# A change to a kernel

A Trainium2 kernel in raw Bass. Each change is traced through the code before it is run; then its result is given, and at the end why.

## The inputs

From the reference program:

~~~python
kernel_name = 'mk_sandwich_d1_jaxref_r8_a1e629'
~~~

The reference program's inputs, by name, type and shape:

~~~text
L0_attn_x: float32 [4, 256, 256]
L0_attn_Wq: float32 [256, 256]
L0_attn_Wk: float32 [256, 256]
L0_attn_Wv: float32 [256, 256]
L0_attn_Wo: float32 [256, 256]
L0_ffn_ln1_w: float32 [256]
L0_ffn_ln2_w: float32 [256]
L0_ffn_Wq: float32 [256, 4096]
L0_ffn_Wk: float32 [256, 512]
L0_ffn_Wv: float32 [256, 512]
L0_ffn_Wo: float32 [4096, 256]
L0_ffn_Wr: float32 [256, 32]
L0_ffn_expert_bias: float32 [32]
L0_ffn_Wg: float32 [32, 256, 128]
L0_ffn_Wu: float32 [32, 256, 128]
L0_ffn_Wd: float32 [32, 128, 256]
L0_ffn_Wsg: float32 [256, 128]
L0_ffn_Wsu: float32 [256, 128]
L0_ffn_Wsd: float32 [128, 256]
~~~

## The kernel

This version passes the check below. Parts that the changes do not touch are left out, as marked.

~~~python
from contextlib import ExitStack
import numpy as np
import concourse.bass as bass
from concourse import mybir
F32 = mybir.dt.float32
F32R = mybir.dt.float32r
BF16 = mybir.dt.bfloat16
ALU = mybir.AluOpType
ACT = mybir.ActivationFunctionType
AX = mybir.AxisListType.X
PART = 128
NB, SEQ, D = 4, 256, 256
NC = D // PART
NTT = SEQ // PART
NT = NB * NTT
SLOT = 2 * NC * SEQ
EPS = 1e-5
# ... lines 18 to 24 left out
KV, DH = 4, 128
# ... lines 26 to 31 left out
NE, TOPK, FF = 32, 8, 128
EW = 2 * NC * FF + D
def wait(eng, sem, value):
    if isinstance(value, int) and value <= 0:
        return
    eng.wait_ge(sem, value)
def three(nc, out, w_hi, w_lo, m_hi, m_lo, start, stop, skip=False):
    nc.tensor.matmul(out, w_lo, m_hi, start=start, stop=False, skip_group_check=skip)
    nc.tensor.matmul(out, w_hi, m_lo, start=False, stop=False, skip_group_check=skip)
    return nc.tensor.matmul(out, w_hi, m_hi, start=False, stop=stop, skip_group_check=skip)
class Machine:
    def __init__(self, nc, ctx):
        self.nc = nc
        self.ctx = ctx
        self.tag = ""
    def sb(self, name, shape, dt=F32, ctx=None):
        return (ctx or self.ctx).enter_context(self.nc.sbuf_tensor(self.tag + name, shape, dt))
# ... lines 49 to 127 stand in the diff
        for c in range(NC):
            scale = 1.0 if self.weight is None else self.weight[:, c:c + 1]
            last = nc.vector.scalar_tensor_tensor(
# ... lines 131 to 136 stand in the diff
    with ExitStack() as ctx:
        w_nat = m.sb("w_nat", [PART, 4, NC, D], ctx=ctx)
        norm = Norm(m, ctx, "ln_x")
# ... lines 140 to 146 stand in the diff
        def w_bank(i):
            return (m.qt_ps, m.pj_ps)[i % 2][:].rearrange("p (c n) -> p c n", c=NC)
        def w_slot(i, part):
# ... lines 150 to 156 left out
        def _(sp):
            x = dram["x"].rearrange("b (t p) d -> p (b t) d", p=PART)
            for t in range(NT):
                sp.dma_start(m.x[:, t, :], x[:, t, :]).then_inc(x_loaded[t], 16)
            sp.dma_start(m.rope[:], dram["rope"]).then_inc(tables_loaded, 16)
            for i, name in enumerate(("ln1_w", "ln2_w")):
                sp.dma_start(m.lnw[:, i, :], dram[name].rearrange("(c p) -> p c", p=PART),
                             allow_slow_non_contiguous=True).then_inc(tables_loaded, 16)
            for dst, src in group_weights(m, dram, 0):
                sp.dma_start(dst, src).then_inc(tables_loaded, 16)
            sp.wait_ge(tables_loaded, 16 * (3 + W_DMAS))
        @block.gpsimd
        def _(pool):
            for buf in (m.ident, m.ident16, m.mask):
                nc.gpsimd.memset(buf[:], 0.0).then_inc(zeroed, 1)
            pool.wait_ge(zeroed, 3)
            for buf in (m.ident, m.ident16):
                nc.gpsimd.affine_select(out=buf[:], in_=buf[:], compare_op=ALU.not_equal, fill=1.0,
                                        base=0, pattern=[[-1, PART]],
                                        channel_multiplier=1).then_inc(const_ready, 1)
            nc.gpsimd.affine_select(out=m.mask[:], in_=m.mask[:], compare_op=ALU.is_ge, fill=NEG,
# ... lines 178 to 229 stand in the diff
    LATE_NEXT = False
    QUERIES_LATE = None
    POOL_NORMALISES = False
    def __init__(self, m, ctx, tag):
        self.m, self.ctx = m, ctx
        m.tag = tag
        sb, sem = self.sb, self.sem
# ... lines 237 to 241 left out
        self.sums = sb("sums", [PART, PAIRS, 2 * NTT])
# ... lines 243 to 266 left out
    def sb(self, name, shape, dt=F32):
        return self.m.sb(name, shape, dt, ctx=self.ctx)
    def sem(self, name):
        return self.m.sem(name, ctx=self.ctx)
    COPIED = 3
    def src(self, it, part, c, t):
        at = part * NC * SEQ + c * SEQ + t * PART
# ... lines 274 to 280 left out
    def pe_scores(self, pe, it, p, P):
# ... lines 282 to 284 left out
        for h in range(2):
            wait(pe, self.exp_done, 2 * P - 1 + h)
            for t in range(NTT):
                lo, width = t * PART, (t + 1) * PART
# ... lines 289 to 302 left out
    def stage(self, it, p, lag):
        P = PAIRS * it + p - lag
        if isinstance(P, int) and not 0 <= P < PAIRS * self.ITS:
            return None
        return it + (p - lag) // PAIRS, (p - lag) % PAIRS, P
# ... lines 308 to 337 left out
    def act_exp(self, act, p, P):
        nc, m = self.m.nc, self.m
        wait(act, self.pt_full, P - PAIRS + 1)
        for h in range(2):
            wait(act, self.max_ready, 2 * P + 1 + h)
            for t in range(NTT):
                lo, width = t * PART, (t + 1) * PART
                k = 2 * h + t
                last = nc.scalar.activation(self.prob[:, p, h, lo:lo + width],
                                            m.s_ps[:, h, lo:lo + width], ACT.Exp,
                                            bias=self.negmax[:, p % 2, t, h:h + 1],
                                            accum_out=self.sums[:, p, k:k + 1])
            last.then_inc(self.exp_done, 1)
    def act_prob_t(self, act, p, P):
        wait(act, self.pt_full, P + 1)
        wait(act, self.pv_done, P - 1)
        self.m.nc.scalar.activation(self.prob_t[:, p % 2, 0, :], self.m.pt_ps[:, 0:2 * PCOLS],
                                    ACT.Copy).then_inc(self.pt_hi, 1)
# ... lines 356 to 376 left out
    def dve_max(self, dve, p, P):
        nc, m = self.m.nc, self.m
        wait(dve, self.exp_done, 2 * P - 2)
        for h in range(2):
            wait(dve, self.s_full, 2 * P + 1 + h)
            for t in range(NTT):
                lo, width = t * PART, (t + 1) * PART
# ... lines 384 to 386 left out
    def dve_normalise(self, dve, p, P):
# ... lines 388 to 393 left out
        for h in range(2):
            for t in range(NTT):
                lo, width = t * PART, (t + 1) * PART
# ... lines 397 to 400 left out
    def pool_normalise(self, pool, p, P):
        wait(pool, self.rsum_ready, P + 1)
        rsum = self.rsum[:, p, :].rearrange("p (h t) -> p h t", h=2)
        for t in range(NTT):
            lo, width = t * PART, (t + 1) * PART
            rows = self.prob[:, p, :, lo:lo + width]
# ... lines 407 to 446 left out
        for first, last in middles:
# ... lines 448 to 455 left out
class AttentionA(Attention):
# ... lines 457 to 461 left out
    def __init__(self, m, ctx):
        super().__init__(m, ctx, "a_")
        sb, sem = self.sb, self.sem
        rest = m.b_w[:, 2 * B_W:4 * B_W]
        def place(n, pattern, **sizes):
            nonlocal rest
            rest, taken = rest[:, n:], rest[:, 0:n]
            return taken.rearrange(pattern, **sizes)
        self.v = place(2 * NTT * HPI * PART, "p (a t h n) -> p a t h n", a=2, t=NTT, h=HPI)
        self.q_stack = place(NTT * HPI * PART, "p (t n) -> p t n", t=NTT)
        self.k_stack = place(NTT * HPI * STACK, "p (t n) -> p t n", t=NTT)
        self.kt = place(2 * PAIRS * SEQ, "p n -> p n")
        self.v_row = sb("v_row", [PART, 2 * NTT * HPI * A_DH])
        self.ot = sb("ot", [PART, 2, SEQ], F32R)
        self.w_raw_hi = sem("w_raw_hi")
        self.stack_hi = sem("stack_hi")
        self.stack_ready = sem("stack_ready")
# ... lines 479 to 488 left out
        at = part * 2 * NC * A_QKV + c * A_QKV
# ... lines 490 to 527 left out
        at = h * SEQ + t * PART
# ... lines 529 to 553 left out
        at = (it % 2) * D
# ... lines 555 to 603 left out
    def act_weights(self, act, it):
        pass
# ... lines 606 to 612 left out
    def act_unit(self, act, it, u):
# ... lines 614 to 616 left out
        if u < NTT:
            wait(act, self.qt_full, PAIRS * it)
            wait(act, self.unit_free, self.UNITS * it)
            q, k, _, qs, ks = self.stack_views(u)
# ... lines 621 to 643 left out
    def build(self, dram):
        nc, m = self.m.nc, self.m
        middles = ((2, self.ITS - 1),)
        block = self.ctx.enter_context(nc.Block())
        @block.sync
        def _(sp):
            def load(it, b):
                if not isinstance(it, int):
                    sp.wait_ge(self.unit_full, self.UNITS * (it - 1) + NTT)
                sp.dma_start(self.src_t[:].bitcast(F32), self.m.act_t[:, bass.ds(b * SLOT, SLOT)].bitcast(F32),
                             ).then_inc(self.src_loaded, 16)
            load(self.COPIED, 1)
            with sp.Fori(2, NB) as b:
                load(2 * b, b)
                load(2 * b + 1, b)
            sp.wait_ge(self.src_loaded, 16 * (self.ITS - self.COPIED))
        @block.gpsimd
        def _(pool):
            for q in range(4):
                pool.wait_ge(self.w_raw_hi, q + 1)
                at = slice(q * WQUART, (q + 1) * WQUART)
                nc.gpsimd.tensor_tensor(m.b_w[:, B_W:2 * B_W][:, at], m.b_w_raw[:, at],
                                        m.b_w[:, at].bitcast(F32), ALU.subtract)
            self.run(pool, self.slot_pool, middles)
        @block.tensor
        def _(pe):
            for u in range(NTT):
                self.pe_unit(pe, 0, u)
            self.pe_queries_t(pe, 0, 0, 0)
            for u in range(NTT, self.UNITS):
                self.pe_unit(pe, 0, u)
            self.run(pe, self.slot_pe, middles)
        @block.scalar
        def _(act):
            def split_weights(q):
                at = slice(q * WQUART, (q + 1) * WQUART)
                nc.scalar.activation(m.b_w[:, at], m.b_w_raw[:, at], ACT.Copy).then_inc(self.w_raw_hi, 1)
            for u in range(NTT):
                split_weights(u)
                self.act_unit(act, 0, u)
            self.act_queries(act, 0, 0, 0)
            for u in range(NTT, self.UNITS):
                split_weights(u)
                self.act_unit(act, 0, u)
            self.run(act, self.slot_act, middles)
        @block.vector
        def _(dve):
            for u in range(self.UNITS):
                self.dve_unit(dve, 0, u)
            self.run(dve, self.slot_dve, middles)
# ... lines 694 to 704 left out
class AttentionB(Attention):
# ... lines 706 to 712 left out
    def __init__(self, m, ctx):
        super().__init__(m, ctx, "b_")
        sb, sem = self.sb, self.sem
# ... lines 716 to 725 left out
        self.w_loaded = sem("w_loaded")
        self.w_hi = sem("w_hi")
# ... lines 728 to 786 left out
        at = h * SEQ + t * PART
# ... lines 788 to 800 left out
        last = three(nc, later, self.v[:, 0, 1, :], self.v[:, 1, 1, :], tail(0), tail(1), False, True)
# ... lines 802 to 845 left out
    def dve_queries(self, dve, it, p, P):
        wait(dve, self.qt_hi, P + 1)
        self.m.nc.vector.tensor_tensor(self.qt[:, p % 2, 1, :], self.m.qt_ps[:],
                                       self.qt[:, p % 2, 0, :].bitcast(F32),
                                       ALU.subtract).then_inc(self.qt_ready, 1)
    def act_unit(self, act, it, u):
        nc, m = self.m.nc, self.m
        wait(act, self.unit_full, self.UNITS * it + u + 1)
        if u == self.KT:
            wait(act, self.s_full, 2 * PAIRS * (it - 1))
            nc.scalar.activation(self.keys(it, 0, SEQ), m.pj_ps[:, 0:SEQ],
                                 ACT.Copy).then_inc(self.kt_hi, 1)
# ... lines 858 to 861 left out
        if u in self.KV_OF:
            wait(act, self.v_ready, it - 1)
            nc.scalar.activation(self.values(it, self.KV_OF[u], 1), m.pj_ps[:, DH:2 * DH],
                                 ACT.Copy).then_inc(self.v_raw, 1)
        nc.scalar.activation(self.raw[:, self.ROT[u] % 2, 0:n], m.pj_ps[:, 0:n],
                             ACT.Copy).then_inc(self.raw_ready, 1)
        act.wait_ge(self.raw_ready, r + 1)
        act.sem_inc(self.unit_free, 1)
    def dve_unit(self, dve, it, u):
        nc, m = self.m.nc, self.m
        if u == self.KT:
            wait(dve, self.kt_hi, it + 1)
            nc.vector.tensor_tensor(self.keys(it, 1, SEQ), m.pj_ps[:, 0:SEQ],
                                    self.keys(it, 0, SEQ).bitcast(F32),
                                    ALU.subtract).then_inc(self.kt_ready, 1)
# ... lines 877 to 882 left out
        out, x, factor = self.rotation(u, self.cos_part, 0)
        nc.vector.tensor_tensor(out, x, factor, ALU.mult).then_inc(self.cos_ready, 1)
    def rotation(self, u, product, kind):
# ... lines 886 to 891 left out
        factor = self.m.rope[:, table + kind, t, :].rearrange("p (a d) -> p a d", a=2)
        factor = factor.unsqueeze(1).to_broadcast([PART, heads, 2, DH // 2])
        x = halves(self.raw)
        return halves(product), x[:, :, ::-1, :] if kind else x, factor
    def pool_unit(self, pool, it, u):
# ... lines 897 to 903 left out
        out, x, factor = self.rotation(u, self.sin_part, 1)
        nc.gpsimd.tensor_tensor(out, x, factor, ALU.mult).then_inc(self.sin_ready, 1)
# ... lines 906 to 915 left out
        nc.gpsimd.tensor_tensor(out, self.cos_part[:, par, 0:n], self.sin_part[:, par, 0:n],
                                ALU.add).then_inc(self.rotated, 1)
# ... lines 918 to 923 left out
    def act_weights(self, act, it):
        if not self.more_weights(it):
            return
        wait(act, self.w_loaded, 16 * W_DMAS * (it // NB + 1))
        wait(act, self.w_done, PAIRS * (it - 2))
        self.m.nc.scalar.activation(self.quarter(it, 0), self.quarter(it), ACT.Copy).then_inc(self.w_hi, 1)
    def slot_pool(self, pool, it, p, units=True):
# ... lines 931 to 935 left out
        if p == PAIRS - 2 and self.more_weights(it):
            wait(pool, self.w_hi, it + 1)
            self.m.nc.gpsimd.tensor_tensor(self.quarter(it, 1), self.quarter(it),
                                           self.quarter(it, 0).bitcast(F32),
                                           ALU.subtract).then_inc(self.w_ready, 1)
    def more_weights(self, it):
        return it < B_ITS - NB if isinstance(it, int) else self.splitting
    def build(self, dram):
        nc, m = self.m.nc, self.m
        middles = ((2, self.ITS - NB), (self.ITS - NB, self.ITS - 1))
        block = self.ctx.enter_context(nc.Block())
        @block.sync
        def _(sp):
            def load_weights(g):
                wait(sp, self.w_ready, 4 * g)
                for dst, src in group_weights(m, dram, g):
                    sp.dma_start(dst, src).then_inc(self.w_loaded, 16)
            def load_batch(it, b):
                if not (isinstance(it, int) and it == self.COPIED):
                    sp.wait_ge(self.unit_full, self.UNITS * it)
# ... lines 956 to 967 left out
            sp.wait_ge(self.src_loaded, 16 * (self.ITS - self.COPIED))
        @block.gpsimd
        def _(pool):
            pool.sem_inc(self.w_ready, 4)
            for u in range(self.UNITS):
                self.pool_unit(pool, 0, u)
            self.run(pool, self.slot_pool, middles)
        @block.tensor
        def _(pe):
            for u in range(self.UNITS):
                self.pe_unit(pe, 0, u)
            self.pe_queries_t(pe, 0, 0, 0)
            self.run(pe, self.slot_pe, middles)
        @block.scalar
        def _(act):
            for u in range(self.UNITS):
                self.act_unit(act, 0, u)
            self.act_queries(act, 0, 0, 0)
            self.run(act, self.slot_act, middles)
        @block.vector
        def _(dve):
            for u in range(self.UNITS):
                self.dve_unit(dve, 0, u)
            self.dve_queries(dve, 0, 0, 0)
            self.run(dve, self.slot_dve, middles)
def join(m):
# ... lines 994 to 1051 stand in the diff
    half = NT * PART // 2
    steps = 2 * (NE + 1)
    with ExitStack() as ctx:
        sb = lambda name, shape, dt=F32: m.sb(name, shape, dt, ctx=ctx)
        sem = lambda name: m.sem(name, ctx=ctx)
        wr_raw = sb("wr_raw", [PART, NC, NE])
        wr = sb("wr", [PART, 2, NC, NE], F32R)
        bias = sb("bias", [PART, NE])
        score = sb("score", [PART, NT, NE])
        biased = sb("biased", [PART, NT, NE])
        best = sb("best", [PART, NT, TOPK])
        struck = sb("struck", [PART, NT, NE])
        gate = sb("gate", [PART, NT, NE])
        gsum = sb("gsum", [PART, NT])
        gate_t = sb("gate_t", [NE, NT * PART])
        w_raw = [sb(f"w_raw{i}", [PART, EW]) for i in range(2)]
        w = [sb(f"w{i}", [PART, 2, EW], F32R) for i in range(2)]
        share = [sb(f"share{i}", [PART, NT * PART]) for i in range(2)]
        silu = [sb(f"silu{i}", [PART, half]) for i in range(2)]
# ... lines 1071 to 1076 stand in the diff
        gates_ready = sem("gates_ready")
        gate_turned, gate_copied, gate_out = sem("gate_turned"), sem("gate_copied"), sem("gate_out")
        w_loaded = [sem(f"w_loaded{i}") for i in range(2)]
# ... lines 1080 to 1085 left out
        scaled_done = sem("scaled_done")
        hidden_done = sem("hidden_done")
# ... lines 1088 to 1094 stand in the diff
        act_b = m.act_t[:].rearrange("p (b n) -> p b n", b=NB)
        UP = 2 * NC * FF
        def tokens(part, c, t):
            at = part * NC * SEQ + c * SEQ + (t % NTT) * PART
            return act_b[:, t // NTT, at:at + PART]
        def half_tokens(part, c, n):
            at = part * NC * SEQ + c * SEQ
            return act_b[:, NB // 2 * n:NB // 2 * (n + 1), at:at + SEQ]
        def loads(e, par):
            raw = w_raw[par][:]
            gu_view = raw[:, 0:UP].rearrange("p (j c i) -> p j c i", j=2, c=NC)
            if isinstance(e, int) and e == 0:
                src = [dram[n].rearrange("(c p) i -> p c i", p=PART) for n in ("wsg", "wsu")]
                down = dram["wsd"]
            else:
                src = [dram[n][bass.ds(e - 1, 1), :, :].rearrange("e (c p) i -> p (e c) i", p=PART)
# ... lines 1111 to 1113 left out
        block = ctx.enter_context(nc.Block())
        @block.sync
        def _(sp):
            def load(e, par):
                wait(sp, dn_ready, e - 1)
                for dst, src in loads(e, par):
                    sp.dma_start(dst, src).then_inc(w_loaded[par], 16)
            def load_share(e, par):
                wait(sp, scaled_done, 2 * (e - 1))
                row = dram["gates"][bass.ds(e - 1, 1), :].to_broadcast([PART, NT * PART])
                sp.dma_start(share[par][:], row).then_inc(share_loaded[par], 16)
            load(0, 0)
            load(1, 1)
            sp.wait_ge(gate_copied, 1)
            sp.dma_start(dram["gates"], gate_t[:]).then_inc(gate_out, 16)
            sp.wait_ge(gate_out, 16)
            load_share(1, 1)
            load(2, 0)
            with sp.Fori(0, NE // 2 - 1) as j:
                for k in range(2):
                    load_share(2 * j + 2 + k, k)
# ... lines 1135 to 1145 stand in the diff
                wait(pe, up_ready, e + 1)
            wait(pe, hidden_done, H - 1)
            for j in range(2):
                for c in range(NC):
                    at = (j * NC + c) * FF
                    last = three(nc, gu[n][j], w[par][:, 0, at:at + FF], w[par][:, 1, at:at + FF],
                                 half_tokens(0, c, n), half_tokens(1, c, n), c == 0, c == NC - 1)
            last.then_inc(gu_full, 1)
        def pe_down(pe, e, n, par, first=False, end=False):
# ... lines 1155 to 1157 left out
            for t in range(NT // 2):
                last = three(nc, sums[:, n * (NT // 2) + t, :],
                             hid[n][:, 0, t * PART:(t + 1) * PART], hid[n][:, 1, t * PART:(t + 1) * PART],
                             w[par][:, 0, UP:EW], w[par][:, 1, UP:EW],
                             first and t % 2 == 0, end and t % 2 == 1, skip=True)
# ... lines 1163 to 1174 stand in the diff
            pe.wait_ge(gates_ready, 1)
            for t in range(NT):
                last = nc.tensor.transpose(m.banks[0:NE, 4 + t // 4, (t % 4) * PART:(t % 4 + 1) * PART],
                                           gate[:, t, :], m.ident[:])
# ... lines 1179 to 1193 left out
        def act_split_up(act, e, par, k):
            wait(act, w_loaded[par], 16 * 3 * (k + 1))
            wait(act, gu_full, 2 * (e - 1))
            nc.scalar.activation(w[par][:, 0, 0:UP], w_raw[par][:, 0:UP], ACT.Copy).then_inc(up_hi, 1)
        def act_split_down(act, e, par):
            wait(act, down_done, 2 * (e - 1))
            nc.scalar.activation(w[par][:, 0, UP:EW], w_raw[par][:, UP:EW], ACT.Copy).then_inc(dn_hi, 1)
        def act_silu(act, e, n):
# ... lines 1202 to 1204 left out
            nc.scalar.activation(silu[n][:], gu[n][0], ACT.Silu).then_inc(silu_done, 1)
        def act_hidden(act, e, n):
            H = 2 * e + n
            wait(act, hidden_done, H + 1)
            wait(act, down_done, H - 1)
            nc.scalar.activation(hid[n][:, 0, :], hidden[n][:], ACT.Copy).then_inc(hid_hi, 1)
        def act_expert(act, e, par, k):
# ... lines 1212 to 1214 left out
            if k is not None:
# ... lines 1216 to 1218 left out
        @block.scalar
        def _(act):
# ... lines 1221 to 1230 stand in the diff
            act_split_up(act, 1, 1, 0)
            act_silu(act, 0, 0)
            act_silu(act, 0, 1)
            act.wait_ge(gate_turned, 1)
            for i in range(2):
                last = nc.scalar.activation(gate_t[:, i * half:(i + 1) * half], m.banks[0:NE, 4 + i, :],
                                            ACT.Copy)
            last.then_inc(gate_copied, 1)
            act_hidden(act, 0, 0)
            with act.Fori(0, NE // 2 - 1) as j:
                for k in range(2):
                    act_expert(act, 2 * j + 1 + k, 1 - k, j + 1)
# ... lines 1243 to 1249 stand in the diff
                                    w[par][:, 0, 0:UP].bitcast(F32), ALU.subtract).then_inc(up_ready, 1)
        def pool_split_down(pool, e, par):
            wait(pool, dn_hi, e + 1)
            nc.gpsimd.tensor_tensor(w[par][:, 1, UP:EW], w_raw[par][:, UP:EW],
                                    w[par][:, 0, UP:EW].bitcast(F32), ALU.subtract).then_inc(dn_ready, 1)
        def pool_scale(pool, e, n, par):
# ... lines 1256 to 1258 left out
            nc.gpsimd.tensor_tensor(scaled[n][:], silu[n][:], share[par][:, n * half:(n + 1) * half],
                                    ALU.mult).then_inc(scaled_done, 1)
# ... lines 1261 to 1268 left out
        def _(pool):
            nc.gpsimd.memset(share[0][:], 1.0).then_inc(ones_ready, 1)
            pool_split_up(pool, 0, 0)
            pool_split_down(pool, 0, 0)
            pool.wait_ge(ones_ready, 1)
            pool_scale(pool, 0, 0, 0)
            pool_split_up(pool, 1, 1)
            pool_scale(pool, 0, 1, 0)
            with pool.Fori(0, NE // 2 - 1) as j:
                for k in range(2):
# ... lines 1279 to 1284 stand in the diff
            wait(dve, hid_ready, H - 1)
            nc.vector.tensor_tensor(hidden[n][:], gu[n][1], scaled[n][:], ALU.mult).then_inc(hidden_done, 1)
        def dve_split(dve, e, n):
            H = 2 * e + n
            wait(dve, hid_hi, H + 1)
            nc.vector.tensor_tensor(hid[n][:, 1, :], hidden[n][:], hid[n][:, 0, :].bitcast(F32),
                                    ALU.subtract).then_inc(hid_ready, 1)
# ... lines 1292 to 1296 left out
        def dve_route(dve):
            n = [0]
            def link(instruction):
                n[0] += 1
                instruction.then_inc(route, 1)
                return n[0]
# ... lines 1303 to 1314 left out
            at = link(nc.vector.tensor_tensor(gate[:], gate[:], score[:], ALU.mult))
            dve.wait_ge(route, at)
            at = link(nc.vector.reduce_sum(gsum[:], gate[:], AX))
            dve.wait_ge(route, at)
            at = link(nc.vector.reciprocal(gsum[:], gsum[:]))
            dve.wait_ge(route, at)
            nc.vector.tensor_tensor(gate[:], gate[:], gsum[:].unsqueeze(2).to_broadcast([PART, NT, NE]),
# ... lines 1322 to 1330 stand in the diff
            dve_split(dve, 0, 0)
# ... lines 1332 to 1347 stand in the diff
        m.banks = ctx.enter_context(nc.psum_tensor("banks", [PART, 8, 512], F32))
        m.s_ps = m.banks[:, 0:2, :]
        m.pt_ps = m.banks[:, 2:4, :].rearrange("p k n -> p (k n)")
        m.qt_ps, m.pj_ps, m.o_ps, m.y_ps = (m.banks[:, 4 + i, :] for i in range(4))
        m.ident = m.sb("ident", [PART, PART])
# ... lines 1353 to 1355 left out
        m.lnw = m.sb("lnw", [PART, 2, NC])
        m.x = m.sb("x", [PART, NT, D])
        m.acc = m.sb("acc", [PART, NT * D])
        m.act_t = m.sb("act_t", [PART, NB * SLOT], F32R)
# ... lines 1360 to 1362 left out
        with ExitStack() as early:
# ... lines 1364 to 1366 left out
            prepare(m, dram)
            with ExitStack() as stage:
                AttentionA(m, stage).build(dram)
            join(m)
        with ExitStack() as stage:
            AttentionB(m, stage).build(dram)
        weights.close()
# ... lines 1374 to 1380 stand in the diff
    "a_wo": "L0_attn_Wo", "ln1_w": "L0_ffn_ln1_w", "ln2_w": "L0_ffn_ln2_w", "b_wq": "L0_ffn_Wq",
    "b_wk": "L0_ffn_Wk", "b_wv": "L0_ffn_Wv", "b_wo": "L0_ffn_Wo", "wr": "L0_ffn_Wr",
# ... lines 1383 to 1392 left out
def kernel(**inputs):
# ... lines 1394 to 1396 left out
    arrays, dram = {}, {}
    for name, source in _NAMES.items():
        a = np.ascontiguousarray(inputs[source])
        arrays["in_" + name] = a
        dram[name] = nc.dram_tensor("in_" + name, a.shape, F32, kind="ExternalInput").ap()
    arrays["rope"] = rope_tables()
    dram["rope"] = nc.dram_tensor("rope", arrays["rope"].shape, F32, kind="ExternalInput").ap()
    dram["gates"] = nc.dram_tensor("gates", (NE, NT * PART), F32, kind="Internal").ap()
    dram["out"] = nc.dram_tensor("out", (NB, SEQ, D), F32, kind="ExternalOutput").ap()
# ... lines 1406 to 1408 left out
~~~

## The check

Each version is built for the chip and then run in the instruction-level simulator with its race detector on. The run must end, and the outputs must be finite and agree with the reference within bounds. A version can fail by a data race, a semaphore race, a deadlock, NaN or inf, wrong values, a read of memory that it has not written, or a refusal by the build. The simulator fills memory that was never written with NaN and refuses most reads of bytes that still belong to an earlier tile.

## Change 1, to the kernel above

~~~diff
--- before.py
+++ after.py
@@ -49,79 +49,102 @@
     def sem(self, name, ctx=None):
         return (ctx or self.ctx).enter_context(self.nc.semaphore(self.tag + name))
 class Norm:
-    def __init__(self, m, ctx, name, rms=False):
-        self.m, self.rms = m, rms
+    LN = (0,)
+    RMS = (2,)
+    LN_AND_RMS = (0, 1)
+    def __init__(self, m, ctx, name, kinds=LN):
+        self.m, self.kinds = m, kinds
+        K = len(kinds)
         self.stats = m.sb(name + "_stats", [PART, NT, 6], ctx=ctx)
         self.mv = m.sb(name + "_mv", [PART, NT, 2], ctx=ctx)
-        self.den = m.sb(name + "_den", [PART, NT], ctx=ctx)
-        self.rstd = m.sb(name + "_rstd", [PART, NT], ctx=ctx)
+        self.den = m.sb(name + "_den", [PART, K, NT], ctx=ctx)
+        self.factor = m.sb(name + "_factor", [PART, K, NT], ctx=ctx)
+        self.shift = m.sb(name + "_shift", [PART, K, NT], ctx=ctx)
         self.step = m.sem(name + "_step", ctx=ctx)
+        self.steps = 0
         self.var_ready = m.sem(name + "_var_ready", ctx=ctx)
         self.root_ready = m.sem(name + "_root_ready", ctx=ctx)
-    def vector(self, dve, tile, arrived=None):
+        self.ready = m.sem(name + "_ready", ctx=ctx)
+    def link(self, instruction):
+        self.steps += 1
+        instruction.then_inc(self.step, 1)
+        return self.steps
+    def moments(self, dve, b, tile, arrived=None):
         nc = self.m.nc
-        for t in range(NT):
+        lo, hi = NTT * b, NTT * (b + 1)
+        mean, var = self.mv[:, lo:hi, 0], self.mv[:, lo:hi, 1]
+        for t in range(lo, hi):
             if arrived:
                 arrived(t)
-            nc.vector.bn_stats(self.stats[:, t, :], tile(t)).then_inc(self.step, 1)
-        for t in range(NT):
-            dve.wait_ge(self.step, t + 1)
-            nc.vector.bn_aggr(self.mv[:, t, :], self.stats[:, t, :]).then_inc(self.step, 1)
-        n = 2 * NT
-        dve.wait_ge(self.step, n)
-        var = self.mv[:, :, 1]
-        if self.rms:
-            nc.vector.tensor_tensor(self.den[:], self.mv[:, :, 0], self.mv[:, :, 0],
-                                    ALU.mult).then_inc(self.step, 1)
-            dve.wait_ge(self.step, n + 1)
-            nc.vector.tensor_tensor(self.rstd[:], self.den[:], var, ALU.add).then_inc(self.step, 1)
-            dve.wait_ge(self.step, n + 2)
-            var = self.rstd[:]
-            n += 2
-        nc.vector.tensor_scalar(self.den[:], var, EPS, None, ALU.add).then_inc(self.var_ready, 1)
-        dve.wait_ge(self.root_ready, 1)
-        nc.vector.reciprocal(self.rstd[:], self.den[:]).then_inc(self.step, 1)
-        dve.wait_ge(self.step, n + 1)
-    def scalar(self, act):
-        act.wait_ge(self.var_ready, 1)
-        self.m.nc.scalar.activation(self.den[:], self.den[:], ACT.Sqrt).then_inc(self.root_ready, 1)
-    def apply(self, out, src, t):
-        r = self.rstd[:, t:t + 1]
-        if self.rms:
-            return self.m.nc.vector.tensor_scalar(out, src, r, None, ALU.mult)
-        return self.m.nc.vector.tensor_scalar(out, src, self.mv[:, t, 0:1], r, ALU.subtract, ALU.mult)
+            at = self.link(nc.vector.bn_stats(self.stats[:, t, :], tile(t)))
+        for t in range(lo, hi):
+            dve.wait_ge(self.step, at - (hi - 1 - t))
+            last = self.link(nc.vector.bn_aggr(self.mv[:, t, :], self.stats[:, t, :]))
+        dve.wait_ge(self.step, last)
+        for i, kind in enumerate(self.kinds):
+            den = self.den[:, i, lo:hi]
+            if kind == 0:
+                last = nc.vector.tensor_scalar(den, var, EPS, None, ALU.add)
+            elif kind == 1:
+                last = nc.vector.tensor_scalar(den, var, 1.0 + EPS, EPS * EPS, ALU.mult, ALU.add)
+            else:
+                at = self.link(nc.vector.tensor_tensor(self.factor[:, i, lo:hi], mean, mean, ALU.mult))
+                dve.wait_ge(self.step, at)
+                last = nc.vector.scalar_tensor_tensor(out=den, in0=self.factor[:, i, lo:hi], scalar=EPS,
+                                                      in1=var, op0=ALU.add, op1=ALU.add)
+        last.then_inc(self.var_ready, 1)
+    def roots(self, act, b):
+        den = self.den[:, :, NTT * b:NTT * (b + 1)]
+        act.wait_ge(self.var_ready, b + 1)
+        self.m.nc.scalar.activation(den, den, ACT.Sqrt).then_inc(self.root_ready, 1)
+    def factors(self, dve, b):
+        nc = self.m.nc
+        lo, hi = NTT * b, NTT * (b + 1)
+        dve.wait_ge(self.root_ready, b + 1)
+        at = self.link(nc.vector.reciprocal(self.factor[:, :, lo:hi], self.den[:, :, lo:hi]))
+        dve.wait_ge(self.step, at)
+        for i in range(len(self.kinds)):
+            last = nc.vector.scalar_tensor_tensor(
+                out=self.shift[:, i, lo:hi], in0=self.mv[:, lo:hi, 0], scalar=-1.0,
+                in1=self.factor[:, i, lo:hi], op0=ALU.mult, op1=ALU.mult)
+        last.then_inc(self.ready, 1)
+    def apply(self, act, out, src, t, i=0):
+        factor = self.factor[:, i, t:t + 1]
+        if t % NTT == 0:
+            act.wait_ge(self.ready, t // NTT + 1)
+        if self.kinds[i] == 2:
+            return self.m.nc.scalar.activation(out, src, ACT.Copy, scale=factor)
+        return self.m.nc.scalar.activation(out, src, ACT.Identity, scale=factor,
+                                           bias=self.shift[:, i, t:t + 1])
 class Turn:
-    def __init__(self, m, ctx, name, src, dst, weight=None):
-        self.m, self.src, self.dst, self.weight = m, src, dst, weight
+    def __init__(self, m, ctx, name, src, dst, first_bank=0, weight=None):
+        self.m, self.src, self.dst, self.weight, self.first_bank = m, src, dst, weight, first_bank
         self.rows_ready = m.sem(name + "_rows_ready", ctx=ctx)
         self.turned = m.sem(name + "_turned", ctx=ctx)
         self.hi_done = m.sem(name + "_hi_done", ctx=ctx)
         self.lo_done = m.sem(name + "_lo_done", ctx=ctx)
     def bank(self, b):
-        return self.m.s_ps[:, b % 2, :].rearrange("p (c t) -> p c t", c=NC)
+        return self.m.banks[:, self.first_bank + b, :].rearrange("p (c t) -> p c t", c=NC)
     def slot(self, b, part, c):
         at = b * SLOT + part * NC * SEQ + c * SEQ
         return self.dst[:, at:at + SEQ]
-    def tensor(self, pe):
+    def tensor(self, pe, b):
         nc = self.m.nc
-        for b in range(NB):
-            wait(pe, self.rows_ready, NTT * (b + 1))
-            wait(pe, self.lo_done, b - 1)
-            for t in range(NTT):
-                for c in range(NC):
-                    last = nc.tensor.transpose(self.bank(b)[:, c, t * PART:(t + 1) * PART],
-                                               self.src[:, NTT * b + t, c * PART:(c + 1) * PART],
-                                               self.m.ident[:])
-            last.then_inc(self.turned, 1)
-    def scalar(self, act):
+        pe.wait_ge(self.rows_ready, b + 1)
+        for t in range(NTT):
+            for c in range(NC):
+                last = nc.tensor.transpose(self.bank(b)[:, c, t * PART:(t + 1) * PART],
+                                           self.src[:, NTT * b + t, c * PART:(c + 1) * PART],
+                                           self.m.ident[:])
+        last.then_inc(self.turned, 1)
+    def scalar(self, act, b):
         nc = self.m.nc
-        for b in range(NB):
-            act.wait_ge(self.turned, b + 1)
-            for c in range(NC):
-                scale = 1.0 if self.weight is None else self.weight[:, c:c + 1]
-                last = nc.scalar.activation(self.slot(b, 0, c), self.bank(b)[:, c, :], ACT.Copy,
-                                            scale=scale)
-            last.then_inc(self.hi_done, 1)
+        act.wait_ge(self.turned, b + 1)
+        for c in range(NC):
+            scale = 1.0 if self.weight is None else self.weight[:, c:c + 1]
+            last = nc.scalar.activation(self.slot(b, 0, c), self.bank(b)[:, c, :], ACT.Copy,
+                                        scale=scale)
+        last.then_inc(self.hi_done, 1)
     def vector(self, dve, b):
         nc = self.m.nc
         dve.wait_ge(self.hi_done, b + 1)
@@ -131,6 +154,11 @@
                 out=self.slot(b, 1, c), in0=self.bank(b)[:, c, :], scalar=scale,
                 in1=self.slot(b, 0, c).bitcast(F32), op0=ALU.mult, op1=ALU.subtract)
         last.then_inc(self.lo_done, 1)
+def pipeline(stages):
+    for s in range(NB + max(lag for lag, _ in stages)):
+        for lag, stage in stages:
+            if 0 <= s - lag < NB:
+                stage(s - lag)
 def prepare(m, dram):
     nc = m.nc
     m.tag = "pre_"
@@ -140,7 +168,8 @@
         turn = Turn(m, ctx, "x", m.rows, m.act_t)
         sem = lambda name: m.sem(name, ctx=ctx)
         x_loaded = [sem(f"x_loaded{t}") for t in range(NT)]
-        w_loaded, tables_loaded = sem("w_loaded"), sem("tables_loaded")
+        w_loaded = [sem(f"w_loaded{i}") for i in range(4)]
+        tables_loaded = sem("tables_loaded")
         zeroed, const_ready = sem("zeroed"), sem("const_ready")
         w_turned, w_hi, w_lo = sem("w_turned"), sem("w_hi"), sem("w_lo")
         block = ctx.enter_context(nc.Block())
@@ -178,52 +207,56 @@
                                     base=0, pattern=[[-1, PART]],
                                     channel_multiplier=1).then_inc(const_ready, 1)
             nc.gpsimd.memset(m.b_w[:, 2 * B_W:4 * B_W].bitcast(F32), 0.0)
+            nc.gpsimd.memset(m.acc[:], 0.0)
+        def pe_weights(pe, i):
+            if i == 0:
+                pe.wait_ge(const_ready, 3)
+            pe.wait_ge(w_loaded[i], 16)
+            wait(pe, w_lo, i - 1)
+            for r in range(NC):
+                for c in range(NC):
+                    last = nc.tensor.transpose(w_bank(i)[:, c, r * PART:(r + 1) * PART],
+                                               w_nat[:, i, r, c * PART:(c + 1) * PART], m.ident[:])
+            last.then_inc(w_turned, 1)
         @block.tensor
         def _(pe):
-            pe.wait_ge(const_ready, 3)
-            for i in range(4):
-                pe.wait_ge(w_loaded, 64)
-                wait(pe, w_lo, i - 1)
-                for r in range(NC):
-                    for c in range(NC):
-                        last = nc.tensor.transpose(w_bank(i)[:, c, r * PART:(r + 1) * PART],
-                                                   w_nat[:, i, r, c * PART:(c + 1) * PART], m.ident[:])
-                last.then_inc(w_turned, 1)
-            turn.tensor(pe)
+            pipeline(((0, lambda i: pe_weights(pe, i)), (1, lambda b: turn.tensor(pe, b))))
         def w_views(i, part):
             src = w_bank(i)
             if i < 3:
                 src = src.rearrange("p c (g n) -> p c g n", g=2)
             return w_slot(i, part), src
         w_scale = [float(A_DH) ** -0.5, 1.0, 1.0, 1.0]
+        def act_weights(act, i):
+            act.wait_ge(w_turned, i + 1)
+            dst, src = w_views(i, 0)
+            nc.scalar.activation(dst, src, ACT.Copy, scale=w_scale[i]).then_inc(w_hi, 1)
+        def act_rows(act, b):
+            for t in range(NTT * b, NTT * (b + 1)):
+                last = norm.apply(act, m.rows[:, t, :], m.x[:, t, :], t)
+            last.then_inc(turn.rows_ready, 1)
         @block.scalar
         def _(act):
             for i, name in enumerate(("a_wq", "a_wk", "a_wv", "a_wo")):
                 act.dma_start(w_nat[:, i, :, :], dram[name].rearrange("(r p) n -> p r n", p=PART),
-                              ).then_inc(w_loaded, 16)
-            norm.scalar(act)
-            for i in range(4):
-                act.wait_ge(w_turned, i + 1)
-                dst, src = w_views(i, 0)
-                nc.scalar.activation(dst, src, ACT.Copy, scale=w_scale[i]).then_inc(w_hi, 1)
-            turn.scalar(act)
+                              ).then_inc(w_loaded[i], 16)
+            pipeline(((0, lambda b: norm.roots(act, b)), (0, lambda i: act_weights(act, i)),
+                      (0, lambda b: act_rows(act, b)), (1, lambda b: turn.scalar(act, b))))
+        def dve_weights(dve, i):
+            dve.wait_ge(w_hi, i + 1)
+            dst, src = w_views(i, 1)
+            hi, _ = w_views(i, 0)
+            for c in range(NC):
+                last = nc.vector.scalar_tensor_tensor(
+                    out=dst[:, c], in0=src[:, c], scalar=w_scale[i], in1=hi[:, c].bitcast(F32),
+                    op0=ALU.mult, op1=ALU.subtract)
+            last.then_inc(w_lo, 1)
         @block.vector
         def _(dve):
-            nc.vector.memset(m.acc[:], 0.0)
-            norm.vector(dve, lambda t: m.x[:, t, :], lambda t: dve.wait_ge(x_loaded[t], 16))
-            for t in range(NT):
-                norm.apply(m.rows[:, t, :], m.x[:, t, :], t).then_inc(turn.rows_ready, 1)
-            for i in range(4):
-                dve.wait_ge(w_hi, i + 1)
-                dst, src = w_views(i, 1)
-                hi, _ = w_views(i, 0)
-                for c in range(NC):
-                    last = nc.vector.scalar_tensor_tensor(
-                        out=dst[:, c], in0=src[:, c], scalar=w_scale[i], in1=hi[:, c].bitcast(F32),
-                        op0=ALU.mult, op1=ALU.subtract)
-                last.then_inc(w_lo, 1)
-            for b in range(NB):
-                turn.vector(dve, b)
+            arrived = lambda t: dve.wait_ge(x_loaded[t], 16)
+            pipeline(((0, lambda b: norm.moments(dve, b, lambda t: m.x[:, t, :], arrived)),
+                      (1, lambda b: turn.vector(dve, b)), (0, lambda b: norm.factors(dve, b)),
+                      (0, lambda i: dve_weights(dve, i))))
 class Attention:
     DRAIN = 5
     ITS = UNITS = 0
@@ -994,58 +1027,47 @@
     nc = m.nc
     m.tag = "join_"
     with ExitStack() as ctx:
-        norms = [Norm(m, ctx, "ln_a"), Norm(m, ctx, "ln_f"), Norm(m, ctx, "rms", rms=True)]
-        turn = Turn(m, ctx, "h", m.rows, m.act_t, m.lnw[:, 0, :])
+        norm_a = Norm(m, ctx, "ln_a")
+        norm_f = Norm(m, ctx, "ln_f", Norm.LN_AND_RMS)
+        turn = Turn(m, ctx, "h", m.rows, m.act_t, weight=m.lnw[:, 0, :])
         acc = m.acc[:].rearrange("p (t d) -> p t d", t=NT)
-        done = m.sem("done", ctx=ctx)
+        attn_ready = m.sem("attn_ready", ctx=ctx)
+        x1_ready = m.sem("x1_ready", ctx=ctx)
         block = ctx.enter_context(nc.Block())
         @block.vector
         def _(dve):
-            norms[0].vector(dve, lambda t: acc[:, t, :])
-            for t in range(NT):
-                norms[0].apply(m.rows[:, t, :], acc[:, t, :], t).then_inc(done, 1)
-            for t in range(NT):
-                dve.wait_ge(done, t + 1)
-                nc.vector.tensor_tensor(m.x[:, t, :], m.x[:, t, :], m.rows[:, t, :],
-                                        ALU.add).then_inc(done, 1)
-            norms[1].vector(dve, lambda t: m.x[:, t, :], lambda t: dve.wait_ge(done, NT + t + 1))
-            for t in range(NT):
-                norms[1].apply(acc[:, t, :], m.x[:, t, :], t).then_inc(done, 1)
-            norms[2].vector(dve, lambda t: acc[:, t, :], lambda t: dve.wait_ge(done, 2 * NT + t + 1))
-            for t in range(NT):
-                norms[2].apply(m.rows[:, t, :], acc[:, t, :], t).then_inc(turn.rows_ready, 1)
-            for b in range(NB):
-                turn.vector(dve, b)
+            def arrived(t):
+                dve.wait_ge(x1_ready, t // NTT + 1)
+            pipeline(((0, lambda b: norm_a.moments(dve, b, lambda t: acc[:, t, :])),
+                      (1, lambda b: norm_f.moments(dve, b, lambda t: m.x[:, t, :], arrived)),
+                      (0, lambda b: norm_a.factors(dve, b)),
+                      (2, lambda b: turn.vector(dve, b)),
+                      (1, lambda b: norm_f.factors(dve, b))))
         @block.scalar
         def _(act):
-            for norm in norms:
-                norm.scalar(act)
-            turn.scalar(act)
+            def attention(b):
+                for t in range(NTT * b, NTT * (b + 1)):
+                    last = norm_a.apply(act, m.rows[:, t, :], acc[:, t, :], t)
+                last.then_inc(attn_ready, 1)
+            def ffn_input(b):
+                for i, out in ((1, m.rows), (0, acc)):
+                    for t in range(NTT * b, NTT * (b + 1)):
+                        last = norm_f.apply(act, out[:, t, :], m.x[:, t, :], t, i)
+                    if i == 1:
+                        last.then_inc(turn.rows_ready, 1)
+            pipeline(((0, lambda b: norm_a.roots(act, b)), (1, lambda b: norm_f.roots(act, b)),
+                      (0, attention), (2, lambda b: turn.scalar(act, b)), (1, ffn_input)))
+        @block.gpsimd
+        def _(pool):
+            for b in range(NB):
+                pool.wait_ge(attn_ready, b + 1)
+                rows = slice(NTT * b, NTT * (b + 1))
+                nc.gpsimd.tensor_tensor(m.x[:, rows, :], m.x[:, rows, :], m.rows[:, rows, :],
+                                        ALU.add).then_inc(x1_ready, 1)
         @block.tensor
         def _(pe):
-            turn.tensor(pe)
-def norm_two(m):
-    nc = m.nc
-    m.tag = "two_"
-    with ExitStack() as ctx:
-        norm = Norm(m, ctx, "rms", rms=True)
-        turn = Turn(m, ctx, "h", m.rows, m.act_t, m.lnw[:, 1, :])
-        acc = m.acc[:].rearrange("p (t d) -> p t d", t=NT)
-        block = ctx.enter_context(nc.Block())
-        @block.vector
-        def _(dve):
-            norm.vector(dve, lambda t: acc[:, t, :])
-            for t in range(NT):
-                norm.apply(m.rows[:, t, :], acc[:, t, :], t).then_inc(turn.rows_ready, 1)
             for b in range(NB):
-                turn.vector(dve, b)
-        @block.scalar
-        def _(act):
-            norm.scalar(act)
-            turn.scalar(act)
-        @block.tensor
-        def _(pe):
-            turn.tensor(pe)
+                turn.tensor(pe, b)
 def experts(m, dram):
     nc = m.nc
     m.tag = "moe_"
@@ -1071,6 +1093,8 @@
         scaled = [sb(f"scaled{i}", [PART, half]) for i in range(2)]
         hidden = [sb(f"hidden{i}", [PART, half]) for i in range(2)]
         hid = [sb(f"hid{i}", [PART, 2, half], F32R) for i in range(2)]
+        norm = Norm(m, ctx, "rms", Norm.RMS)
+        turn = Turn(m, ctx, "h", m.rows, m.act_t, first_bank=4, weight=m.lnw[:, 1, :])
         final = Norm(m, ctx, "ln_o")
         wr_loaded, wr_hi, wr_ready = sem("wr_loaded"), sem("wr_hi"), sem("wr_ready")
         routed, sigmoid_done, route = sem("routed"), sem("sigmoid_done"), sem("route")
@@ -1088,7 +1112,10 @@
         hid_hi = sem("hid_hi")
         hid_ready = sem("hid_ready")
         down_done = sem("down_done")
-        ended, ln_done, added, out_done = sem("ended"), sem("ln_done"), sem("added"), sem("out_done")
+        ended = sem("ended")
+        ln_done = sem("ln_done")
+        added, last_added = sem("added"), sem("last_added")
+        out_done = sem("out_done")
         acc = m.acc[:].rearrange("p (t d) -> p t d", t=NT)
         gu = [[m.banks[:, 2 * i + j, :] for j in range(2)] for i in range(2)]
         sums = m.banks[:, 4:8, :].rearrange("p k (a d) -> p (k a) d", a=2)
@@ -1135,11 +1162,14 @@
                     load(2 * j + 3 + k, 1 - k)
             load_share(NE, 0)
             sp.wait_ge(share_loaded[0], 16 * (NE // 2))
-            for t in range(NT):
-                sp.wait_ge(added, t + 1)
-                sp.dma_start(dram["out"].rearrange("b (t p) d -> p (b t) d", p=PART)[:, t, :],
-                             m.rows[:, t, :]).then_inc(out_done, 16)
-            sp.wait_ge(out_done, 16 * NT)
+            for b in range(NB):
+                if b < NB - 1:
+                    sp.wait_ge(added, b + 1)
+                else:
+                    sp.wait_ge(last_added, 1)
+                sp.dma_start(dram["out"].rearrange("b (t p) d -> b p t d", p=PART)[b],
+                             m.rows[:, NTT * b:NTT * (b + 1), :]).then_inc(out_done, 16)
+            sp.wait_ge(out_done, 16 * NB)
         def pe_up(pe, e, n, par):
             H = 2 * e + n
             if n == 0:
@@ -1163,12 +1193,17 @@
             last.then_inc(down_done, 1)
         @block.tensor
         def _(pe):
-            pe.wait_ge(wr_ready, 1)
-            for t in range(NT):
-                for c in range(NC):
-                    last = three(nc, gu[1][1][:, t * NE:(t + 1) * NE], tokens(0, c, t), tokens(1, c, t),
-                                 wr[:, 0, c, :], wr[:, 1, c, :], c == 0, c == NC - 1)
-            last.then_inc(routed, 1)
+            def router(b):
+                if b == 0:
+                    pe.wait_ge(wr_ready, 1)
+                pe.wait_ge(turn.lo_done, b + 1)
+                for t in range(NTT * b, NTT * (b + 1)):
+                    for c in range(NC):
+                        last = three(nc, gu[1][1][:, t * NE:(t + 1) * NE], tokens(0, c, t),
+                                     tokens(1, c, t), wr[:, 0, c, :], wr[:, 1, c, :],
+                                     c == 0, c == NC - 1)
+                last.then_inc(routed, 1)
+            pipeline(((0, lambda b: turn.tensor(pe, b)), (1, router)))
             pe_up(pe, 0, 0, 0)
             pe.wait_ge(sigmoid_done, 1)
             pe_up(pe, 0, 1, 0)
@@ -1221,10 +1256,17 @@
             act.dma_start(wr_raw[:], dram["wr"].rearrange("(c p) e -> p c e", p=PART)).then_inc(wr_loaded, 16)
             act.dma_start(bias[:], dram["expert_bias"].rearrange("(o e) -> o e", o=1).to_broadcast([PART, NE])
                           ).then_inc(wr_loaded, 16)
+            norm.roots(act, 0)
             act.wait_ge(wr_loaded, 32)
             nc.scalar.activation(wr[:, 0, :, :], wr_raw[:], ACT.Copy).then_inc(wr_hi, 1)
+            def rows(b):
+                for t in range(NTT * b, NTT * (b + 1)):
+                    last = norm.apply(act, m.rows[:, t, :], acc[:, t, :], t)
+                last.then_inc(turn.rows_ready, 1)
+            pipeline(((0, lambda b: b and norm.roots(act, b)), (1, lambda b: turn.scalar(act, b)),
+                      (0, rows)))
             act_split_up(act, 0, 0, 0)
-            act.wait_ge(routed, 1)
+            act.wait_ge(routed, NB)
             nc.scalar.activation(score[:].rearrange("p t e -> p (t e)"), gu[1][1][:, 0:NT * NE],
                                  ACT.Sigmoid).then_inc(sigmoid_done, 1)
             act_split_down(act, 0, 0)
@@ -1243,7 +1285,11 @@
             act_expert(act, NE - 1, 1, NE // 2)
             act_expert(act, NE, 0, None)
             act_hidden(act, NE, 1)
-            final.scalar(act)
+            def output(b):
+                for t in range(NTT * b, NTT * (b + 1)):
+                    last = final.apply(act, m.rows[:, t, :], acc[:, t, :], t)
+                last.then_inc(ln_done, 1)
+            pipeline(((1, output), (0, lambda b: final.roots(act, b))))
         def pool_split_up(pool, e, par):
             wait(pool, up_hi, e + 1)
             nc.gpsimd.tensor_tensor(w[par][:, 1, 0:UP], w_raw[par][:, 0:UP],
@@ -1279,6 +1325,11 @@
                     pool_expert(pool, 2 * j + 1 + k, 1 - k, j + 1)
             pool_expert(pool, NE - 1, 1, NE // 2)
             pool_expert(pool, NE, 0, NE // 2, more=False)
+            for b in range(NB - 1):
+                pool.wait_ge(ln_done, b + 1)
+                rows = slice(NTT * b, NTT * (b + 1))
+                nc.gpsimd.tensor_tensor(m.rows[:, rows, :], m.rows[:, rows, :], m.x[:, rows, :],
+                                        ALU.add).then_inc(added, 1)
         def dve_hidden(dve, e, n):
             H = 2 * e + n
             wait(dve, scaled_done, H + 1)
@@ -1322,9 +1373,12 @@
                                     ALU.mult).then_inc(gates_ready, 1)
         @block.vector
         def _(dve):
+            norm.moments(dve, 0, lambda t: acc[:, t, :])
             dve.wait_ge(wr_hi, 1)
             nc.vector.tensor_tensor(wr[:, 1, :, :], wr_raw[:], wr[:, 0, :, :].bitcast(F32),
                                     ALU.subtract).then_inc(wr_ready, 1)
+            pipeline(((0, lambda b: b and norm.moments(dve, b, lambda t: acc[:, t, :])),
+                      (1, lambda b: turn.vector(dve, b)), (0, lambda b: norm.factors(dve, b))))
             dve_route(dve)
             dve_hidden(dve, 0, 0)
             dve_hidden(dve, 0, 1)
@@ -1332,16 +1386,19 @@
             with dve.Fori(1, NE + 1) as e:
                 dve_expert(dve, e)
             dve_split(dve, NE, 1)
-            dve.wait_ge(down_done, steps)
-            for t in range(NT):
-                nc.vector.tensor_tensor(acc[:, t, :], sums[:, t, :], acc[:, t, :], ALU.add).then_inc(ended, 1)
-            final.vector(dve, lambda t: acc[:, t, :], lambda t: dve.wait_ge(ended, t + 1))
-            for t in range(NT):
-                final.apply(m.rows[:, t, :], acc[:, t, :], t).then_inc(ln_done, 1)
-            for t in range(NT):
-                dve.wait_ge(ln_done, t + 1)
-                nc.vector.tensor_tensor(m.rows[:, t, :], m.rows[:, t, :], m.x[:, t, :],
-                                        ALU.add).then_inc(added, 1)
+            def total(b):
+                dve.wait_ge(down_done, steps - 1 if b < NB // 2 else steps)
+                rows = slice(NTT * b, NTT * (b + 1))
+                nc.vector.tensor_tensor(acc[:, rows, :], sums[:, rows, :], acc[:, rows, :],
+                                        ALU.add).then_inc(ended, 1)
+            def arrived(t):
+                dve.wait_ge(ended, t // NTT + 1)
+            pipeline(((0, total), (1, lambda b: final.factors(dve, b)),
+                      (0, lambda b: final.moments(dve, b, lambda t: acc[:, t, :], arrived))))
+            dve.wait_ge(ln_done, NB)
+            rows = slice(NTT * (NB - 1), NT)
+            nc.vector.tensor_tensor(m.rows[:, rows, :], m.rows[:, rows, :], m.x[:, rows, :],
+                                    ALU.add).then_inc(last_added, 1)
 def program(nc, dram):
     with ExitStack() as ctx:
         m = Machine(nc, ctx)
@@ -1374,7 +1431,6 @@
         with ExitStack() as late:
             m.tag = ""
             m.rows = m.sb("rows2", [PART, NT, D], ctx=late)
-            norm_two(m)
             experts(m, dram)
 _NAMES = {
     "x": "L0_attn_x", "a_wq": "L0_attn_Wq", "a_wk": "L0_attn_Wk", "a_wv": "L0_attn_Wv",
~~~

### Trace

1. Diff hunks, in order.
 - `Norm`: `den`, `factor` and `shift` become [PART, K, NT]. The work splits per batch into `moments`, `roots`, `factors` and `apply`, with semaphores `step`, `var_ready`, `root_ready` and `ready`. `apply` moves to the Scalar engine.
 - `Turn`: per-batch methods, with bank `first_bank + b` (0–3 or 4–7) instead of two alternating banks. `rows_ready` counts one per batch.
 - `pipeline`: emits stages by lag in Python.
 - `prepare`: `w_loaded` becomes four semaphores, the `m.acc` memset moves to gpsimd, and the tensor, scalar and vector programs become pipelines.
 - `join`: two norms instead of three, the x+rows add goes to gpsimd, and `attn_ready` and `x1_ready` are added. `norm_two` is removed.
 - `experts`: gains `norm` and `turn` (banks 4–7), a per-batch router and output tail, and `last_added`; `ended`, `ln_done` and `added` count batches.
 - `program`: drops the `norm_two(m)` call.

2. `Norm.moments`, counted for b=0 with kind 0. Two `bn_stats` give step 1 and 2, so `at`=2. For t=0 the wait is 2-(2-1-0)=1, and for t=1 it is 2. The two `bn_aggr` give 3 and 4, and `dve.wait_ge(self.step, last)` waits 4. Then `den` gets var+EPS and `var_ready` reaches 1. `factors(0)` links step 5 and waits 5. `self.steps` follows emission order on one queue, so every target is reached by what precedes it.

3. Is the combined RMS factor right? LN gives y=(x-mean)/sqrt(var+e). Its mean square plus e is (var + e·var + e²)/(var+e). Dividing y by that root leaves (x-mean)/sqrt(var(1+e)+e²). Kind 1 computes `1.0 + EPS` times var plus `EPS * EPS`, and `shift` is -mean·factor. The algebra closes. For kind 2, `factor` holds mean² as scratch. A step wait stands between its write and its read, and the reciprocal later overwrites it only after `root_ready`.

4. Operand legality. `apply` uses a [P,1] scale and a [P,1] bias; the Trainium skill's ScalarE page allows both as per-partition pointers. The new gpsimd `tensor_tensor` operands are `m.x`, `m.rows` and `m.acc`, all in SBUF, so no PSUM reaches gpsimd. The `sums` read stays on the Vector engine with only one PSUM tensor input.

5. Banks in `prepare`. `turn` takes banks 0–3 with `first_bank=0`. `w_bank` alternates `qt_ps` and `pj_ps`, banks 4 and 5. They are disjoint. `pe_weights(2)` reuses bank 4 after `wait(pe, w_lo, 1)`, which follows both readers of weight 0.

6. `prepare` unrolled, with NB=4 and NTT=2.
 - PE: s=0: `pe_weights(0)`. s=1: `pe_weights(1)`, `turn.tensor(0)`.
 - Scalar, from `(0, norm.roots), (0, act_weights), (0, act_rows), (1, turn.scalar)`: s=0: roots(0), weights(0), rows(0). s=1: roots(1), weights(1), rows(1), turn.scalar(0).
 - Vector, from `(0, moments), (1, turn.vector), (0, factors), (0, dve_weights)`: s=0: moments(0), factors(0), weights(0). s=1: moments(1), turn.vector(0), factors(1), weights(1).

7. Trip s=0 with values. moments(0) makes `var_ready` 1, roots(0) makes `root_ready` 1, and factors(0) makes `ready` 1. `pe_weights(0)` makes `w_turned` 1, `act_weights(0)` makes `w_hi` 1 and `dve_weights(0)` makes `w_lo` 1. `act_rows(0)` waits `ready` ≥ 1 and raises `rows_ready` to 1. The first trip runs.

8. Trip s=1. Vector runs moments(1), so `var_ready` is 2; Scalar runs roots(1), so `root_ready` is 2. PE runs `pe_weights(1)` with no `w_lo` wait (value 0), so `w_turned` is 2, and `act_weights(1)` raises `w_hi` to 2. PE then runs `turn.tensor(0)` on `rows_ready` 1, so `turned` is 1.
 Scalar next enters `act_rows(1)`, first tile t=2. Since `t % NTT == 0`, `act.wait_ge(self.ready, t // NTT + 1)` waits `ready` ≥ 2. Does anything raise it? Only `last.then_inc(self.ready, 1)` in `factors`, and the second such increment is `factors(1)` on Vector.
 Vector, after moments(1), enters `turn.vector(0)`, which executes `dve.wait_ge(self.hi_done, b + 1)`, that is `hi_done` ≥ 1. `factors(1)` comes after it in the same stream.
 `hi_done` is raised only by `last.then_inc(self.hi_done, 1)` in `Turn.scalar`, and `turn.scalar(0)` stands after `act_rows(1)` in the Scalar stream.

9. Is there an escape? The two values are `ready`=1 and `hi_done`=0. Scalar waits for `ready` 2 before reaching the increment of `hi_done`, and Vector waits for `hi_done` 1 before reaching the increment of `ready`. Each engine follows its own instruction stream, and the skill's PSUM page states that the Scalar and Vector queues are strict FIFO, so neither later increment can overtake its blocked wait. No other engine touches either semaphore. `x_loaded`, weight timing and PE progress do not change it, so the cycle closes on every schedule.

10. Does `join` share the cycle? Vector at step s: a.moments(s), f.moments(s-1), a.factors(s), turn.vector(s-2), f.factors(s-1). Scalar: a.roots(s), f.roots(s-1), attention(s), turn.scalar(s-2), ffn_input(s-1). Here a.factors(s) precedes turn.vector(s-2), so attention(s) is satisfied before turn.scalar(s-2). f.factors(s-1) follows turn.vector(s-2), and ffn_input(s-1) likewise follows turn.scalar(s-2). f.moments(s-1) waits for `x1_ready`, fed by attention of the previous step. No cycle.

11. `experts`. Vector: moments(s), turn.vector(s-1), factors(s). Scalar: roots(s), turn.scalar(s-1), rows(s). Scalar turns before it asks for `ready`, so the orders agree; `prepare` has the two swapped. In the tail, output(s-1) needs factors(s-1), emitted at step s behind total(s), which needs only `down_done`. `steps - 1` = 65 covers the first half of the sums, as n=0 of the last expert raises it. `added` reaches 3 for the first three batches and `last_added` covers the fourth, matching the sync waits.

12. Weighing. The arithmetic, banks and operands hold in the printed lines, and the other two pipelines run in consistent order. The first and certain failure to expect is in `prepare` at s=1: `act_rows(1)` before `turn.scalar(0)` on Scalar, against `turn.vector(0)` before `factors(1)` on Vector. The forecast is a hang.

Verdict before the run: it deadlocks (chance of passing: 2 in 100).

### Result

The version deadlocked.

~~~text
DeadlockException: Deadlock detected!
simulate(): machine quiescent with 37 timeline(s) still parked — deadlock:
  core 0 I-110: parked on SemWait { wait: SyncWait { sync_type: semaphore, id: 104, ant_name: Some("pre_x_rows_ready"), wait_mode: sem_ge_imm, wait_value: Some(2), wait_reg: None }, receive_overhead_ns: 29 }
  core 0 I-148: parked on SemWait { wait: SyncWait { sync_type: semaphore, id: 103, ant_name: Some("pre_ln_x_ready"), wait_mode: sem_ge_imm, wait_value: Some(2), wait_reg: None }, receive_overhead_ns: 8 }
[cut]
~~~

## Trying a fix

Steps 8 and 9 found it: `pre_ln_x_ready` parked at 2 is Scalar in `act_rows(1)`; `pre_x_rows_ready` parked at 2 is PE in `turn.tensor(1)`, starved behind it. The rest is cut. `factors(1)` must precede `turn.vector(0)`, the order `join` already uses.

~~~diff
--- before.py
+++ after.py
@@ -256,5 +256,5 @@
             arrived = lambda t: dve.wait_ge(x_loaded[t], 16)
             pipeline(((0, lambda b: norm.moments(dve, b, lambda t: m.x[:, t, :], arrived)),
-                      (1, lambda b: turn.vector(dve, b)), (0, lambda b: norm.factors(dve, b)),
+                      (0, lambda b: norm.factors(dve, b)), (1, lambda b: turn.vector(dve, b)),
                       (0, lambda i: dve_weights(dve, i))))
 class Attention:
~~~

`factors(1)` now needs only `roots(1)`, which Scalar runs first in its step, so `ready` reaches 2 before Vector waits for `hi_done`. `dve_weights(1)` still follows `turn.vector(0)`, but no wait ahead of that needs `w_lo` beyond 1. No count, buffer or bank changes. The remaining risk is a fault in `join` or `experts` that the hang kept hidden; their printed orders look consistent, so a pass is expected. Chance of passing: 86 in 100.

The patched version passed the check.

The run confirms that this order of `prepare` ends and that `join` and `experts`, which the hang had hidden, pass too; the patched version was not run on a chip. The patch cures the fault and keeps the whole change. It gives up `turn.vector(0)` ahead of `factors(1)`, which waits for `roots(1)`. Scalar's list in `prepare` was another place: `turn.scalar` before `act_rows`, as `experts` orders them. So `factors(1)` need not precede `turn.vector(0)` if Scalar's list changes instead. `join` has the patch's order only for `norm_a`; the factors of `norm_f`, which feed its `turn`, come after `turn.vector`, and Scalar there has `turn.scalar` before `ffn_input`.

## Why change 1 failed

The rule comes from the code: each engine's stream reaches its waits in program order, so a wait placed ahead of an increment holds that increment back. The Trainium skill gives each engine its own program counter and strict FIFO queues for these two, so a chip would hang too (not run). Before the change Vector finished the norm and all its `apply` calls before its first `turn.vector`, and Scalar's `apply` wait did not exist.

The trace in hindsight. The forecast was right. Step 8 decided it, with step 9 closing the escape. One detail of step 4 is false: `m.acc` is the operand of the new gpsimd `memset`, not of a new gpsimd `tensor_tensor`, whose operands are only `m.x` and `m.rows`; all are in SBUF, so its conclusion holds. Steps 10 and 11, on `join` and `experts`, are borne out by the patched version passing, since the patch leaves their pipelines alone. Step 11's claim that n=0 of the last expert raises `down_done` to 65 rests partly on the left-out calls of `pe_down`, which set their number and order.

To carry over. When per-batch stages are software-pipelined on several in-order engines, unroll each stream until every lagged stage has entered, and check that no wait stands ahead of an increment in its own stream on which it depends, directly or through the waits of other engines.
